# A change to a kernel

A Trainium2 kernel in Tile for eight cores. Each change is traced through the code before it is run; then its result is given, and at the end why.

## The reference

~~~python
import numpy as np
import jax
import jax.numpy as jnp
def _softmax(x, axis=-1):
    return jax.nn.softmax(x, axis=axis)
def _gelu(x):
    return jax.nn.gelu(x, approximate=True)
def _silu(x):
    return jax.nn.silu(x)
def _sigmoid(x):
    return jax.nn.sigmoid(x)
def _layernorm(x, axis=-1, eps=1e-05):
    m = jnp.mean(x, axis=axis, keepdims=True)
    v = jnp.var(x, axis=axis, keepdims=True)
    return (x - m) / jnp.sqrt(v + eps)
def _scatter_add(tgt, idx, src, axis=0):
    return tgt.at[idx].add(src)
def _segment_sum(src, seg, n):
    return jax.ops.segment_sum(src, seg, n)
kernel_name = 'mk_prb_d1_jaxref_r2_24aaca'
def setup_float32(seed: int=0):
    np.random.seed(seed)
    _w = jnp.asarray
    def _L0_attn_setup():
        import jax, jax.numpy as jnp
        import numpy as np
        EMB = 512
        HEADS = 16
        HEAD_DIM = EMB // HEADS
        key = jax.random.key(0)
        ks = jax.random.split(key, 5)
        B, N = (2, 1024)
        x = jax.random.normal(ks[0], (B, N, EMB), dtype=jnp.float32)
        lim_qkv = 1.0 / np.sqrt(EMB)
        qkv_w = jax.random.uniform(ks[1], (3 * EMB, EMB), minval=-lim_qkv, maxval=lim_qkv, dtype=jnp.float32)
        qkv_b = jax.random.uniform(ks[2], (3 * EMB,), minval=-lim_qkv, maxval=lim_qkv, dtype=jnp.float32)
        proj_w = jax.random.uniform(ks[3], (EMB, EMB), minval=-lim_qkv, maxval=lim_qkv, dtype=jnp.float32)
        proj_b = jax.random.uniform(ks[4], (EMB,), minval=-lim_qkv, maxval=lim_qkv, dtype=jnp.float32)
        return {'x': x, 'qkv_w': qkv_w, 'qkv_b': qkv_b, 'proj_w': proj_w, 'proj_b': proj_b}
    _L0_attn_in = _L0_attn_setup()
    def _L0_ffn_setup():
        import jax, jax.numpy as jnp
        import numpy as np
        TOP_K = 2
        key = jax.random.key(0)
        ks = jax.random.split(key, 6)
        B, S, D, E = (8, 2048, 512, 8)
        s = 1.0 / np.sqrt(D)
        return {'x': jax.random.normal(ks[0], (B, S, D), dtype=jnp.float32), 'Wr': jax.random.normal(ks[1], (D, E), dtype=jnp.float32) * s, 'br': jnp.zeros((E,), dtype=jnp.float32), 'W1': jax.random.normal(ks[2], (E, D, D), dtype=jnp.float32) * s, 'b1': jnp.zeros((E, D), dtype=jnp.float32), 'W2': jax.random.normal(ks[3], (E, D, D), dtype=jnp.float32) * s, 'b2': jnp.zeros((E, D), dtype=jnp.float32)}
    _L0_ffn_in = _L0_ffn_setup()
    _d = {'L0_attn_x': _L0_attn_in['x'], 'L0_attn_qkv_w': _L0_attn_in['qkv_w'], 'L0_attn_qkv_b': _L0_attn_in['qkv_b'], 'L0_attn_proj_w': _L0_attn_in['proj_w'], 'L0_attn_proj_b': _L0_attn_in['proj_b'], 'L0_ffn_Wr': _L0_ffn_in['Wr'], 'L0_ffn_br': _L0_ffn_in['br'], 'L0_ffn_W1': _L0_ffn_in['W1'], 'L0_ffn_b1': _L0_ffn_in['b1'], 'L0_ffn_W2': _L0_ffn_in['W2'], 'L0_ffn_b2': _L0_ffn_in['b2']}
    _x0 = _d['L0_attn_x']
    _d['L0_attn_x'] = jax.random.normal(jax.random.fold_in(jax.random.key(0), 1), (4, 2048, 512), dtype=_x0.dtype)
    del _x0
    return _d
def reference_float32(L0_attn_x, L0_attn_qkv_w, L0_attn_qkv_b, L0_attn_proj_w, L0_attn_proj_b, L0_ffn_Wr, L0_ffn_br, L0_ffn_W1, L0_ffn_b1, L0_ffn_W2, L0_ffn_b2):
    def _L0_attn_ref(x, qkv_w, qkv_b, proj_w, proj_b):
        import jax, jax.numpy as jnp
        import numpy as np
        EMB = 512
        HEADS = 16
        HEAD_DIM = EMB // HEADS
        B, N, C = x.shape
        scale = HEAD_DIM ** (-0.5)
        qkv = jnp.einsum('bnc,dc->bnd', x, qkv_w) + qkv_b
        qkv = qkv.reshape(B, N, 3, HEADS, HEAD_DIM).transpose(2, 0, 3, 1, 4)
        q, k, v = (qkv[0], qkv[1], qkv[2])
        attn = jnp.einsum('bhqd,bhkd->bhqk', q, k) * scale
        attn = jax.nn.softmax(attn, axis=-1)
        out = jnp.einsum('bhqk,bhkd->bhqd', attn, v)
        out = out.transpose(0, 2, 1, 3).reshape(B, N, C)
        return jnp.einsum('bnc,dc->bnd', out, proj_w) + proj_b
    def _L0_ffn_ref(x, Wr, br, W1, b1, W2, b2):
        import jax, jax.numpy as jnp
        import numpy as np
        TOP_K = 2
        k = TOP_K
        scores0 = x[:, 0, :] @ Wr + br
        _, idx = jax.lax.top_k(scores0, k)
        W1g, b1g = (W1[idx], b1[idx])
        W2g, b2g = (W2[idx], b2[idx])
        h = jnp.einsum('bsd,bkde->bkse', x, W1g) + b1g[:, :, None, :]
        h = jax.nn.gelu(h, approximate=False)
        o = jnp.einsum('bkse,bkef->bksf', h, W2g) + b2g[:, :, None, :]
        return jnp.sum(o, axis=1) / k
    x = L0_attn_x
    xn = _layernorm(x, axis=-1)
    x = x + _L0_attn_ref(xn, L0_attn_qkv_w, L0_attn_qkv_b, L0_attn_proj_w, L0_attn_proj_b) + _L0_ffn_ref(xn, L0_ffn_Wr, L0_ffn_br, L0_ffn_W1, L0_ffn_b1, L0_ffn_W2, L0_ffn_b2)
    return x
_drawn_inputs = setup_float32
def setup_float32(seed=0):
    import zlib
    import numpy as np
    out = dict(_drawn_inputs(seed))
    spreads = {'L0_ffn_br': (0.0, 0.1), 'L0_ffn_b1': (0.0, 0.1), 'L0_ffn_b2': (0.0, 0.1)}
    factors = {'L0_attn_qkv_w': 3.531, 'L0_attn_qkv_b': 4.175, 'L0_attn_proj_b': 3.037}
    for name, (base, spread) in spreads.items():
        noise = np.random.default_rng([zlib.crc32(name.encode()), seed]).standard_normal(out[name].shape)
        drawn = base * np.exp(spread * noise) if base else spread * noise
        out[name] = jnp.asarray(drawn.astype(out[name].dtype))
    for name, factor in factors.items():
        out[name] = (out[name] * factor).astype(out[name].dtype)
    return out
def setup_inputs():
    return {k: jnp.asarray(v).astype(jnp.bfloat16) for k, v in setup_float32(0).items()}
def reference(**inputs):
    out = reference_float32(**{k: v.astype(jnp.float32) for k, v in inputs.items()})
    return jax.tree.map(lambda v: v.astype(jnp.bfloat16), out)
~~~

## The kernel

This version passes the check below. Lines that stand in the diff are not repeated here, as marked.

~~~python
import concourse.bass as bass
import concourse.tile as tile
from contextlib import ExitStack
from concourse import masks, mybir
F32 = mybir.dt.float32
BF16 = mybir.dt.bfloat16
I32 = mybir.dt.int32
U32 = mybir.dt.uint32
AF = mybir.ActivationFunctionType
# ... lines 10 to 15 stand in the diff
QC = 256
EPS = 1e-5
SCALE = 32 ** -0.5
GAMMA = 70.0
def input_shard_spec():
    return {"L0_attn_x": (("core_a", "core_b"), None, None)}
def kernel(tc: tile.TileContext, ins: dict, outs: list) -> None:
    nc = tc.nc
    ins = {k: v[tuple(slice(None) for _ in v.shape)] for k, v in ins.items()}
    x = ins["L0_attn_x"]
    qkv_w, qkv_b = ins["L0_attn_qkv_w"], ins["L0_attn_qkv_b"]
    proj_w, proj_b = ins["L0_attn_proj_w"], ins["L0_attn_proj_b"]
    Wr, br = ins["L0_ffn_Wr"], ins["L0_ffn_br"]
    W1, b1 = ins["L0_ffn_W1"], ins["L0_ffn_b1"]
    W2, b2 = ins["L0_ffn_W2"], ins["L0_ffn_b2"]
    out = outs[0][:, :, :].flatten_outer_dims()
    pid = nc.sync.partition_id()
    half = pid % 2
# ... lines 34 to 191 stand in the diff
            nc.vector.bn_stats(st6[:], x0r[:])
# ... lines 193 to 205 stand in the diff
            nc.vector.tensor_scalar(t1[:], t1[:], rs[:], None, op0=ALU.mult)
            sc = const.tile([1, 8], F32, name="r_sc")
            nc.vector.tensor_tensor(sc[:], t1[:], brr[:], op=ALU.add)
            mx = const.tile([1, 8], F32, name="r_mx")
            ix = const.tile([1, 8], U32, name="r_ix")
            nc.vector.max(mx[:], sc[:])
            nc.vector.max_index(ix[:], mx[:], sc[:])
            return ix
        w1t = [const.tile([128, 4, D], BF16, name=f"w1_{e}") for e in range(2)]
        w2t = [const.tile([128, 4, D], BF16, name=f"w2_{e}") for e in range(2)]
# ... lines 216 to 355 stand in the diff
~~~

## The check

Each version is built for the chip and then run in the instruction-level simulator with its race detector on. The run must end, and the outputs must be finite and agree with the reference within bounds. A version can fail by a data race, a semaphore race, a deadlock, NaN or inf, wrong values, a read of memory that it has not written, or a refusal by the build. The simulator fills memory that was never written with NaN and refuses most reads of bytes that still belong to an earlier tile. Tile gives a tile its slot at its first write; tiles of one tag take their slots in the order in which the code first writes them, while other ready work may be reordered; a deadlock over slots is found when the kernel is built. The race detector takes semaphore waits and drains, with what follows from them, as order. Queue order serves between TensorE's matmuls and transposes, except in the row-tile case below; on another engine it does not order a compute instruction's write after an earlier compute instruction's read, whatever the distance. It also counts as data races, when nothing orders them, two engines on one PSUM bank and 32-partition quadrant, reads included; two matmuls from different row tiles of one tiling mode into one bank and quadrant; and two Pool instructions in which different Q7 cores both read or both write the same 16 partitions, the cores being counted from each operand's start partition. A wait on an engine's compute instruction covers its earlier compute instructions. Most reads of SBUF or PSUM bytes last written under another tensor's name are refused, padding included.

## Change 1, to the kernel above

~~~diff
--- before.py
+++ after.py
@@ -10,6 +10,8 @@
 ALU = mybir.AluOpType
 AX = mybir.AxisListType
 ACT = mybir.EngineType.Activation
+PE = mybir.EngineType.PE
+DVE = mybir.EngineType.DVE
 PSUM = bass.MemoryType.PSUM
 D = 512
 OWN = 1024
@@ -34,158 +36,149 @@
     base_own = nc.sync.snap(half * OWN)
     base_oth = nc.sync.snap(OWN - half * OWN)
     with ExitStack() as st:
+        st.enter_context(tc.manual_schedule(engines={PE, ACT, DVE}))
         const = st.enter_context(tc.tile_pool(name="const", bufs=1))
-        work = st.enter_context(tc.tile_pool(name="work", bufs=3))
-        pp = st.enter_context(tc.tile_pool(name="pp", bufs=6))
+        work = st.enter_context(tc.tile_pool(name="work", bufs=2))
+        lnp = st.enter_context(tc.tile_pool(name="lnp", bufs=3))
+        pp = st.enter_context(tc.tile_pool(name="pp", bufs=3))
+        pap = st.enter_context(tc.tile_pool(name="pap", bufs=3))
         shp = st.enter_context(tc.tile_pool(name="shp", bufs=1))
         qp = st.enter_context(tc.tile_pool(name="qp", bufs=6))
-        xt = [const.tile([128, 2, D], BF16, name=f"x{i}") for i in range(8)]
-        def load_x(i):
-            base = base_own if i < 4 else base_oth
-            src = x[0, bass.ds(base + (i % 4) * 256, 256), :]
-            nc.sync.dma_start(out=xt[i][:], in_=src.rearrange("(t p) d -> p t d", p=128))
+        xt = [const.tile([128, 2, D], BF16, name=f"x{i}") for i in range(4)]
+        xt += [shp.tile([128, 2, D], BF16, name=f"x{i}", offset=16 * 1024 + (i - 4) * 2048) for i in range(4, 8)]
+        def load_x(eng, i, bases):
+            src = x[0, bass.ds(bases[i // 4] + (i % 4) * 256, 256), :]
+            eng.dma_start(out=xt[i][:], in_=src.rearrange("(t p) d -> p t d", p=128))
         qw_v = qkv_w.rearrange("(b p) d -> p b d", p=128)
         wraw = shp.tile([128, 12, D], BF16, name="wraw", offset=0)
         praw = shp.tile([128, 4, D], BF16, name="praw", offset=12 * 1024)
+        bases = [base_own, base_oth]
+        nc.scalar.dma_start(out=wraw[:, 4, :], in_=qw_v[:, 4, :])
         for i in range(8):
-            load_x(i)
-        for blk in (4, 0, 8):
-            nc.scalar.dma_start(out=wraw[:, blk, :], in_=qw_v[:, blk, :])
+            load_x(nc.sync, i, bases)
+        epst = const.tile([128, 1], F32, name="epst")
+        nc.gpsimd.memset(epst[:], EPS)
+        warm = const.tile([128, 1], F32, name="warm")
+        nc.scalar.activation(warm[:], epst[:], AF.Sqrt)
+        ident = const.tile([128, 128], BF16, name="ident")
+        masks.make_identity(nc, ident[:])
         qb = const.tile([128, 12], BF16, name="qb")
         nc.gpsimd.dma_start(out=qb[:], in_=qkv_b.rearrange("(b p) -> p b", p=128))
+        nc.scalar.dma_start(out=wraw[:, 0, :], in_=qw_v[:, 0, :])
+        nc.sync.dma_start(out=wraw[:, 8, :], in_=qw_v[:, 8, :])
         bvb = const.tile([128, D], BF16, name="bvb")
-        nc.gpsimd.dma_start(out=bvb[:], in_=qkv_b[1024:1536].unsqueeze(0).broadcast_to([128, D]))
+        nc.sync.dma_start(out=bvb[:], in_=qkv_b[1024:1536].unsqueeze(0).broadcast_to([128, D]))
+        x0r = const.tile([1, D], BF16, name="x0r")
+        nc.sync.dma_start(out=x0r[:], in_=x[0, 0:1, :])
+        x0c = const.tile([128, 4], BF16, name="x0c")
+        nc.sync.dma_start(out=x0c[:], in_=x[0, 0, :].rearrange("(k p) -> p k", p=128))
+        wr = const.tile([128, 4, 8], BF16, name="wr")
+        nc.sync.dma_start(out=wr[:], in_=Wr.rearrange("(k p) e -> p k e", p=128))
+        brr = const.tile([1, 8], BF16, name="brr")
+        nc.sync.dma_start(out=brr[:], in_=br.unsqueeze(0))
         for g in range(1, 4):
             for part in range(3):
-                nc.scalar.dma_start(out=wraw[:, part * 4 + g, :], in_=qw_v[:, part * 4 + g, :])
+                nc.sync.dma_start(out=wraw[:, part * 4 + g, :], in_=qw_v[:, part * 4 + g, :])
         nc.sync.dma_start(out=praw[:], in_=proj_w.rearrange("(b p) d -> p b d", p=128))
-        ident = const.tile([128, 128], BF16, name="ident")
-        masks.make_identity(nc, ident[:])
-        identf = const.tile([128, 128], F32, name="identf")
-        nc.vector.tensor_copy(identf[:], ident[:])
+        onesb = const.tile([128, 128], BF16, name="onesb")
+        nc.gpsimd.memset(onesb[:], 1.0)
         halves = const.tile([128, 32], BF16, name="halves")
         nc.gpsimd.memset(halves[:], 0.5)
-        onesb = const.tile([128, 128], BF16, name="onesb")
-        nc.gpsimd.memset(onesb[:], 1.0)
-        onesf = const.tile([4, 128], F32, name="onesf")
-        nc.gpsimd.memset(onesf[:], 1.0)
-        blk4 = const.tile([128, 4], BF16, name="blk4")
-        nc.gpsimd.memset(blk4[:], 0.0)
+        selr = const.tile([128, 128], BF16, name="selr")
+        nc.gpsimd.memset(selr[:], 0.0)
+        blk = const.tile([128, 128], BF16, name="blk")
+        nc.gpsimd.memset(blk[:], 0.0)
         for j in range(4):
-            nc.gpsimd.memset(blk4[32 * j:32 * j + 32, j:j + 1], 1.0)
-        epst = const.tile([128, 1], F32, name="epst")
-        nc.gpsimd.memset(epst[:], EPS)
+            nc.gpsimd.memset(selr[32 * j:32 * j + 1, :], 1.0)
+            nc.gpsimd.memset(blk[32 * j:32 * j + 32, 32 * j:32 * j + 32], 1.0)
+        sel3 = const.tile([3, 128], BF16, name="sel3")
+        nc.gpsimd.memset(sel3[:], 1.0)
+        nc.gpsimd.memset(sel3[0:1, :], 2.0)
         qbf = const.tile([128, 8], F32, name="qbf")
-        nc.vector.tensor_copy(qbf[:], qb[:, 0:8])
         xnT = [const.tile([128, 4, 256], BF16, name=f"xnT{i}") for i in range(8)]
-        xn = {}
-        def ln_pair(i):
-            st6 = work.tile([128, 2, 6], F32, name="st6")
-            mv = work.tile([128, 2, 2], F32, name="mv")
-            sd = work.tile([128, 2], F32, name="sd")
-            rs = work.tile([128, 2], F32, name="rs")
-            nm = work.tile([128, 2], F32, name="nm")
+        xn, mvs, sds = {}, {}, {}
+        def ln_stats(i):
+            st6 = lnp.tile([128, 2, 6], F32, name="st6")
+            mvs[i] = lnp.tile([128, 2, 2], F32, name="mv")
+            sds[i] = lnp.tile([128, 2], F32, name="sd")
             for t in range(2):
                 nc.vector.bn_stats(st6[:, t, :], xt[i][:, t, :])
-                nc.vector.bn_aggr(mv[:, t, :], st6[:, t, :])
-            nc.scalar.activation(sd[:], mv[:, :, 1], AF.Sqrt, bias=epst[:])
-            nc.vector.reciprocal(rs[:], sd[:])
-            nc.vector.scalar_tensor_tensor(nm[:], mv[:, :, 0], -1.0, rs[:], op0=ALU.mult, op1=ALU.mult)
-            xn[i] = work.tile([128, 2, D], BF16, name="xn")
+                nc.vector.bn_aggr(mvs[i][:, t, :], st6[:, t, :])
+            nc.scalar.activation(sds[i][:], mvs[i][:, :, 1], AF.Sqrt, bias=epst[:])
+        def ln_apply(i):
+            rs = lnp.tile([128, 2], F32, name="rs")
+            nm = lnp.tile([128, 2], F32, name="nm")
+            nc.vector.reciprocal(rs[:], sds[i][:])
+            nc.vector.scalar_tensor_tensor(nm[:], mvs[i][:, :, 0], -1.0, rs[:], op0=ALU.mult, op1=ALU.mult)
+            xn[i] = lnp.tile([128, 2, D], BF16, name="xn")
             nc.gpsimd.tensor_scalar(xn[i][:, 0, :], xt[i][:, 0, :], rs[:, 0:1], nm[:, 0:1], op0=ALU.mult, op1=ALU.add)
-            nc.scalar.activation(xn[i][:, 1, :], xt[i][:, 1, :], AF.Identity, bias=nm[:, 1:2], scale=rs[:, 1:2])
-        def transpose_pair(pool, i):
-            ps = pool.tile([128, 4, 256], BF16, name="m")
-            for t in range(2):
+            nc.vector.tensor_scalar(xn[i][:, 1, :], xt[i][:, 1, :], rs[:, 1:2], nm[:, 1:2], op0=ALU.mult, op1=ALU.add)
+        def transpose_pair(ps, i):
+            for t in (1, 0):
                 for k in range(4):
                     nc.tensor.transpose(ps[:, k, t * 128:t * 128 + 128], xn[i][:, t, k * 128:k * 128 + 128], ident[:])
-            nc.scalar.copy(xnT[i][:], ps[:])
+            nc.scalar.copy(xnT[i][:], ps)
         wT = const.tile([128, 12, 4, 128], BF16, name="wT")
         pT = const.tile([128, 4, D], BF16, name="pT")
-        def w_transpose(pool, blks, eng):
-            ps = pool.tile([128, 2, 4, 128], BF16, name="m")
-            for j, blk in enumerate(blks):
+        def w_transpose(ps, blks, cp):
+            ps = ps.rearrange("p (j k c) -> p j k c", j=2, k=4)
+            for j, b in enumerate(blks):
                 for k in range(4):
-                    nc.tensor.transpose(ps[:, j, k, :], wraw[:, blk, k * 128:k * 128 + 128], ident[:])
-            for j, blk in enumerate(blks):
-                (nc.scalar.copy if eng == "a" else nc.vector.tensor_copy)(wT[:, blk], ps[:, j])
-        def p_transpose(pool, k):
-            ps = pool.tile([128, D], BF16, name="m")
-            for b in range(4):
-                nc.tensor.transpose(ps[:, b * 128:b * 128 + 128], praw[:, b, k * 128:k * 128 + 128], ident[:])
-            nc.vector.tensor_copy(pT[:, k, :], ps[:])
-        QT = [[None] * 4 for c in range(4)]
-        CR = [[None] * 4 for c in range(4)]
-        KT = [[const.tile([128, 256], BF16, name=f"KT{g}_{i}") for i in range(8)] for g in range(4)]
-        V = [[const.tile([128, 2, 128], BF16, name=f"V{g}_{i}") for i in range(8)] for g in range(4)]
-        k2s = const.tile([128, 16], F32, name="k2s")
-        def q_proj(pool, c, g):
-            ps = pool.tile([128, QC], F32, name="m")
-            for k in range(4):
-                nc.tensor.matmul(ps[:], wT[:, g, k, :], xnT[c][:, k, :], start=k == 0, stop=k == 3)
-            QT[c][g] = qp.tile([128, QC], BF16, name="QT")
-            nc.vector.tensor_scalar(QT[c][g][:], ps[:], qbf[:, g:g + 1], None, op0=ALU.add)
-        knp = {}
-        def k_proj(pool, g, i):
-            ps = pool.tile([128, 256], F32, name="m")
-            for k in range(4):
-                nc.tensor.matmul(ps[:], wT[:, 4 + g, k, :], xnT[i][:, k, :], start=k == 0, stop=k == 3)
-            nc.vector.tensor_scalar(KT[g][i][:], ps[:], qbf[:, 4 + g:5 + g], None, op0=ALU.add)
-            if i == 0:
-                knp[g] = work.tile([128, 16, 4], F32, name="kn")
-            sq = work.tile([128, 256], BF16, name="sq")
-            nc.gpsimd.tensor_tensor(sq[:], KT[g][i][:], KT[g][i][:], op=ALU.mult)
-            nps = pool.tile([128, 2, 4], F32, name="m")
-            for t in range(2):
-                nc.tensor.matmul(nps[:, t, :], sq[:, t * 128:t * 128 + 128], blk4[:], start=True, stop=True)
-            nc.vector.tensor_copy(knp[g][:, 2 * i:2 * i + 2, :], nps[:])
-        def k_max(pool, g):
-            m4 = work.tile([128, 4], F32, name="m4")
-            nc.vector.tensor_reduce(m4[:], knp[g][:].rearrange("p t h -> p h t"), op=ALU.max, axis=AX.X)
-            tp = pool.tile([4, 128], F32, name="m")
-            nc.tensor.transpose(tp[:], m4[:], identf[:])
-            mm = work.tile([4, 1], F32, name="mm")
-            nc.vector.tensor_reduce(mm[:], tp[:], op=ALU.max, axis=AX.X)
-            dg = work.tile([4, 4], F32, name="dg")
-            nc.vector.tensor_scalar(dg[:], identf[0:4, 0:4], mm[:], SCALE * SCALE, op0=ALU.mult, op1=ALU.mult)
-            bp = pool.tile([128, 4], F32, name="m")
-            nc.tensor.matmul(bp[:], onesf[:], dg[:], start=True, stop=True)
-            nc.vector.tensor_copy(k2s[:, 4 * g:4 * g + 4], bp[:])
-        def q_shift(pool, c, g):
-            sq = work.tile([128, 256], BF16, name="sq")
-            nc.gpsimd.tensor_tensor(sq[:], QT[c][g][:], QT[c][g][:], op=ALU.mult)
-            nps = pool.tile([128, 2, 4], F32, name="m")
-            for t in range(2):
-                nc.tensor.matmul(nps[:, t, :], sq[:, t * 128:t * 128 + 128], blk4[:], start=True, stop=True)
-            b = work.tile([128, 2, 4], F32, name="qn")
-            nc.vector.tensor_tensor(b[:], nps[:], k2s[:, 4 * g:4 * g + 4].unsqueeze(1).broadcast_to([128, 2, 4]), op=ALU.mult)
+                    nc.tensor.transpose(ps[:, j, k, :], wraw[:, b, k * 128:k * 128 + 128], ident[:])
+            for j, b in enumerate(blks):
+                cp(wT[:, b], ps[:, j])
+        def p_transpose(ps, k0):
+            ps = ps.rearrange("p (k c) -> p k c", k=2)
+            for k in range(2):
+                for b in range(4):
+                    nc.tensor.transpose(ps[:, k, b * 128:b * 128 + 128], praw[:, b, (k0 + k) * 128:(k0 + k) * 128 + 128], ident[:])
+            nc.vector.tensor_copy(pT[:, k0:k0 + 2, :], ps)
+        QT, CR, sqq = {}, {}, {}
+        KT = [[const.tile([128, 512], BF16, name=f"KT{g}_{i}") for i in range(4)] for g in range(4)]
+        V = [[const.tile([128, 4, 128], BF16, name=f"V{g}_{i}") for i in range(4)] for g in range(4)]
+        kmx = [const.tile([128, 8], F32, name=f"kmx{g}") for g in range(4)]
+        k2 = [const.tile([128, 1], F32, name=f"k2_{g}") for g in range(4)]
+        sqk = {}
+        def q_proj(ps, c, g):
+            for k in range(4):
+                nc.tensor.matmul(ps, wT[:, g, k, :], xnT[c][:, k, :], start=k == 0, stop=k == 3)
+            QT[c, g] = qp.tile([128, QC], BF16, name="QT")
+            nc.vector.tensor_scalar(QT[c, g][:], ps, qbf[:, g:g + 1], None, op0=ALU.add)
+            sqq[c, g] = work.tile([128, QC], BF16, name="sqq")
+            nc.gpsimd.tensor_tensor(sqq[c, g][:], QT[c, g][:], QT[c, g][:], op=ALU.mult)
+        def q_shift(ps, c, g):
+            nc.tensor.matmul(ps, blk[:], sqq[c, g][:], start=True, stop=True)
+            b = work.tile([128, QC], F32, name="qn")
+            nc.vector.tensor_scalar(b[:], ps, k2[g][:], None, op0=ALU.mult)
             nc.vector.tensor_scalar(b[:].bitcast(I32), b[:].bitcast(I32), 1, None, op0=ALU.logical_shift_right)
             nc.vector.tensor_scalar(b[:].bitcast(I32), b[:].bitcast(I32), float(0x1FC00100), None, op0=ALU.add)
-            ct = work.tile([128, 2, 4, 32], BF16, name="ct")
-            nc.gpsimd.memset(ct[:], 0.0)
-            nc.vector.tensor_scalar(ct[:, :, :, 0], b[:], -1.0 / SCALE, GAMMA / SCALE, op0=ALU.mult, op1=ALU.add)
-            tp = pool.tile([128, QC], BF16, name="m")
-            for t in range(2):
-                nc.tensor.transpose(tp[:, t * 128:t * 128 + 128], ct[:, t].rearrange("p h z -> p (h z)"), ident[:])
-            CR[c][g] = qp.tile([128, QC], BF16, name="CR")
-            nc.vector.tensor_copy(CR[c][g][:], tp[:])
-        def v_proj(pool, g, i):
-            ps = pool.tile([128, 2, 128], F32, name="m")
-            for t in range(2):
+            CR[c, g] = qp.tile([128, QC], BF16, name="CR")
+            nc.vector.tensor_scalar(CR[c, g][:], b[:], -1.01 / SCALE, GAMMA / SCALE, op0=ALU.mult, op1=ALU.add)
+        def k_proj(ps, g, i, on_act=False):
+            for k in range(4):
+                nc.tensor.matmul(ps, wT[:, 4 + g, k, :], xnT[i][:, k, :], start=k == 0, stop=k == 3)
+            dst = KT[g][i // 2][:, (i % 2) * 256:(i % 2) * 256 + 256]
+            if on_act:
+                nc.scalar.activation(dst, ps, AF.Identity, bias=qbf[:, 4 + g:5 + g])
+            else:
+                nc.vector.tensor_scalar(dst, ps, qbf[:, 4 + g:5 + g], None, op0=ALU.add)
+            sqk[g, i] = work.tile([128, 256], BF16, name="sqk", bufs=4)
+            nc.gpsimd.tensor_tensor(sqk[g, i][:], dst, dst, op=ALU.mult)
+        def k_norm(ps, g, i):
+            nc.tensor.matmul(ps, blk[:], sqk[g, i][:], start=True, stop=True)
+            nc.vector.tensor_reduce(kmx[g][:, i:i + 1], ps, op=ALU.max, axis=AX.X)
+        def k_max(g):
+            nc.vector.tensor_reduce(k2[g][:], kmx[g][:], op=ALU.max, axis=AX.X)
+            nc.vector.tensor_scalar(k2[g][:], k2[g][:], SCALE * SCALE, None, op0=ALU.mult)
+        def v_proj(ps, g, i):
+            ps = ps.rearrange("p (t c) -> p t c", t=4)
+            for t in range(4):
                 for k in range(4):
-                    nc.tensor.matmul(ps[:, t, :], xnT[i][:, k, t * 128:t * 128 + 128], wT[:, 8 + g, k, :],
+                    nc.tensor.matmul(ps[:, t, :], xnT[2 * i + t // 2][:, k, (t % 2) * 128:(t % 2) * 128 + 128], wT[:, 8 + g, k, :],
                                      start=k == 0, stop=k == 3)
-            nc.vector.tensor_tensor(V[g][i][:], ps[:], bvb[:, g * 128:g * 128 + 128].unsqueeze(1).broadcast_to([128, 2, 128]),
+            nc.vector.tensor_tensor(V[g][i][:], ps, bvb[:, g * 128:g * 128 + 128].unsqueeze(1).broadcast_to([128, 4, 128]),
                                     op=ALU.add)
-        def routing(pool):
-            x0r = const.tile([1, D], BF16, name="x0r")
-            nc.gpsimd.dma_start(out=x0r[:], in_=x[0, 0:1, :])
-            x0c = const.tile([128, 4], BF16, name="x0c")
-            nc.gpsimd.dma_start(out=x0c[:], in_=x[0, 0, :].rearrange("(k p) -> p k", p=128))
-            wr = const.tile([128, 4, 8], BF16, name="wr")
-            nc.gpsimd.dma_start(out=wr[:], in_=Wr.rearrange("(k p) e -> p k e", p=128))
-            brr = const.tile([1, 8], BF16, name="brr")
-            nc.gpsimd.dma_start(out=brr[:], in_=br.unsqueeze(0))
+        def routing(ps):
             st6 = const.tile([1, 6], F32, name="r_st")
             mv = const.tile([1, 2], F32, name="r_mv")
             rs = const.tile([1, 1], F32, name="r_rs")
@@ -193,13 +186,12 @@
             nc.vector.bn_aggr(mv[:], st6[:])
             nc.scalar.activation(rs[:], mv[:, 1:2], AF.Sqrt, bias=epst[0:1, :])
             nc.vector.reciprocal(rs[:], rs[:])
-            ps = pool.tile([1, 16], F32, name="m")
-            for k in range(4):
-                nc.tensor.matmul(ps[:, 0:8], x0c[:, k:k + 1], wr[:, k, :], start=k == 0, stop=k == 3)
-            for k in range(4):
-                nc.tensor.matmul(ps[:, 8:16], onesb[:, 0:1], wr[:, k, :], start=k == 0, stop=k == 3)
+            for k in range(4):
+                nc.tensor.matmul(ps[0:1, 0:8], x0c[:, k:k + 1], wr[:, k, :], start=k == 0, stop=k == 3)
+            for k in range(4):
+                nc.tensor.matmul(ps[0:1, 8:16], onesb[:, 0:1], wr[:, k, :], start=k == 0, stop=k == 3)
             d = const.tile([1, 16], F32, name="r_d")
-            nc.vector.tensor_copy(d[:], ps[:])
+            nc.vector.tensor_copy(d[:], ps[0:1, 0:16])
             t1 = const.tile([1, 8], F32, name="r_t1")
             nc.vector.tensor_scalar(t1[:], d[:, 8:16], mv[:, 0:1], None, op0=ALU.mult)
             nc.vector.tensor_tensor(t1[:], d[:, 0:8], t1[:], op=ALU.subtract)
@@ -216,140 +208,239 @@
         b1t = [const.tile([128, 4], BF16, name=f"b1_{e}") for e in range(2)]
         b1f = [const.tile([128, 4], F32, name=f"b1f_{e}") for e in range(2)]
         brow = const.tile([3, D], BF16, name="brow")
-        sel3 = const.tile([3, 128], BF16, name="sel3")
         def load_experts(ix):
-            nc.gpsimd.memset(sel3[:], 1.0)
-            nc.gpsimd.memset(sel3[0:1, :], 2.0)
             nc.sync.dma_start(out=brow[0:1, :], in_=proj_b.unsqueeze(0))
+            rr = [nc.sync.value_load(ix[0:1, e:e + 1], min_val=0, max_val=7) for e in range(2)]
             for e in range(2):
-                r = nc.sync.value_load(ix[0:1, e:e + 1], min_val=0, max_val=7)
-                nc.sync.dma_start(out=w1t[e][:], in_=W1[bass.ds(r, 1), :, :].rearrange("o (k p) f -> p (o k) f", p=128))
-                nc.sync.dma_start(out=w2t[e][:], in_=W2[bass.ds(r, 1), :, :].rearrange("o (k p) f -> p (o k) f", p=128))
-                nc.sync.dma_start(out=b1t[e][:], in_=b1[bass.ds(r, 1), :].rearrange("o (k p) -> p (o k)", p=128))
-                nc.sync.dma_start(out=brow[1 + e:2 + e, :], in_=b2[bass.ds(r, 1), :])
+                nc.sync.dma_start(out=w1t[e][:], in_=W1[bass.ds(rr[e], 1), :, :].rearrange("o (k p) f -> p (o k) f", p=128))
+                nc.sync.dma_start(out=b1t[e][:], in_=b1[bass.ds(rr[e], 1), :].rearrange("o (k p) -> p (o k)", p=128))
+            for e in range(2):
+                nc.sync.dma_start(out=w2t[e][:], in_=W2[bass.ds(rr[e], 1), :, :].rearrange("o (k p) f -> p (o k) f", p=128))
+                nc.sync.dma_start(out=brow[1 + e:2 + e, :], in_=b2[bass.ds(rr[e], 1), :])
+        HT = [const.tile([128, 2, 2, 4, 128], BF16, name=f"HT{c}") for c in range(4)]
+        def ffn1(ps, e, h2, c):
+            ps = ps.rearrange("p (h t q) -> p h t q", h=2, t=2)
+            if h2 == 0 and c == 0:
                 nc.vector.tensor_copy(b1f[e][:], b1t[e][:])
-        HT = [const.tile([128, 4, OWN], BF16, name=f"HT{e}") for e in range(2)]
-        def ffn1(pool, e, hb, c):
-            ps = pool.tile([128, 256], F32, name="m")
-            for k in range(4):
-                nc.tensor.matmul(ps[:], w1t[e][:, k, hb * 128:hb * 128 + 128], xnT[c][:, k, :], start=k == 0, stop=k == 3)
-            nc.vector.tensor_scalar(HT[e][:, hb, c * 256:c * 256 + 256], ps[:], b1f[e][:, hb:hb + 1], None, op0=ALU.add)
-        def gelu():
-            for e in range(2):
-                for h in range(2):
-                    sl = HT[e][:, 2 * h:2 * h + 2, :]
-                    nc.scalar.activation(sl, sl, AF.Gelu)
+            for h in range(2):
+                hb = 2 * h2 + h
+                for k in range(4):
+                    nc.tensor.matmul(ps[:, h].rearrange("p t q -> p (t q)"), w1t[e][:, k, hb * 128:hb * 128 + 128], xnT[c][:, k, :],
+                                     start=k == 0, stop=k == 3)
+            for h in range(2):
+                hb = 2 * h2 + h
+                nc.vector.tensor_scalar(HT[c][:, :, e, hb, :], ps[:, h], b1f[e][:, hb:hb + 1], None, op0=ALU.add)
+        def gelu(c):
+            sl = HT[c][:].rearrange("p a b c d -> p (a b c d)")
+            nc.scalar.activation(sl, sl, AF.Gelu)
+        def res(c, t):
+            return HT[c][:, t].rearrange("p a b c -> p (a b c)").bitcast(F32)
+        def ffn2(ps, c, t, part):
+            if part == 0:
+                nc.tensor.matmul(ps, sel3[:], brow[:], start=True, stop=False)
+            for k in range(4):
+                nc.tensor.matmul(ps, HT[c][:, t, part, k, :], w2t[part][:, k, :], start=False, stop=part == 1 and k == 3)
+            if part == 1:
+                nc.vector.scalar_tensor_tensor(res(c, t), ps, 0.5, xt[c][:, t, :], op0=ALU.mult, op1=ALU.add)
         OT = [const.tile([128, 4, QC], BF16, name=f"OT{c}") for c in range(4)]
-        def attn_step(c, g, i, acc):
-            P = []
-            S = [psS.tile([128, 2, 512], F32, name="S") for _ in range(2)]
+        T2 = const.tile([128, QC], F32, name="T2")
+        nc.gpsimd.memset(T2[:], 0.0)
+        Pt, PA, S = {}, {}, {}
+        def qk(n, c, g, i):
+            S[n] = [psS.tile([128, 2, 512], F32, name="S") for _ in range(2)]
             for j in range(4):
                 sl = slice(32 * j, 32 * j + 32)
-                nc.tensor.matmul(S[j // 2][:, j % 2, :].rearrange("p (b q) -> p b q", b=2), onesb[sl, :],
-                                 CR[c][g][sl, :].unsqueeze(1).broadcast_to([32, 2, QC]),
+                nc.tensor.matmul(S[n][j // 2][:, j % 2, :].rearrange("p (b q) -> p b q", b=2), selr[sl, :],
+                                 CR[c, g][sl, :].unsqueeze(1).broadcast_to([32, 2, QC]),
                                  start=True, stop=False, skip_group_check=True)
             for kb in range(2):
                 for j in range(4):
                     sl = slice(32 * j, 32 * j + 32)
-                    nc.tensor.matmul(S[j // 2][:, j % 2, kb * 256:kb * 256 + 256],
-                                     KT[g][i][sl, kb * 128:kb * 128 + 128],
-                                     QT[c][g][sl, :], start=False, stop=True, skip_group_check=True)
+                    o = (i % 2) * 256 + kb * 128
+                    nc.tensor.matmul(S[n][j // 2][:, j % 2, kb * 256:kb * 256 + 256], KT[g][i // 2][sl, o:o + 128],
+                                     QT[c, g][sl, :], start=False, stop=True, skip_group_check=True)
+        def expo(n):
+            Pt[n] = pp.tile([128, 4, 2, QC], BF16, name="P")
             for h in range(2):
-                p = pp.tile([128, 2, 512], BF16, name="P")
-                nc.scalar.activation(p[:], S[h][:], AF.Exp, scale=SCALE)
-                P.append(p)
+                nc.scalar.activation(Pt[n][:, 2 * h:2 * h + 2].rearrange("p j b q -> p j (b q)"), S[n][h][:], AF.Exp, scale=SCALE)
+        def padd(n):
+            PA[n] = pap.tile([128, 4, QC], BF16, name="PA")
+            nc.vector.tensor_tensor(PA[n][:], Pt[n][:, :, 0, :], Pt[n][:, :, 1, :], op=ALU.add)
+        def av(n, g, i, acc):
             for kb in range(2):
-                first, last = i == 0 and kb == 0, i == 7 and kb == 1
                 for j in range(4):
-                    rhs = P[j // 2][:, j % 2, kb * 256:kb * 256 + 256]
-                    nc.tensor.matmul(acc[32 * j:32 * j + 32, 0:256], V[g][i][:, kb, 32 * j:32 * j + 32], rhs,
-                                     start=first, stop=last, skip_group_check=True)
-                for j in range(4):
-                    rhs = P[j // 2][:, j % 2, kb * 256:kb * 256 + 256]
-                    nc.tensor.matmul(acc[32 * j:32 * j + 32, 256:512], halves[:], rhs,
-                                     start=False, stop=last, skip_group_check=True)
-        def attn_end(c, g, acc):
-            rec = work.tile([128, 256], F32, name="rec")
-            nc.vector.reciprocal(rec[:], acc[:, 256:512])
-            nc.vector.tensor_tensor(OT[c][:, g, :], acc[:, 0:256], rec[:], op=ALU.mult)
-        def chunk_out(pool, c):
-            mine = work.tile([128, 2, D], BF16, name="mine")
-            for t in range(2):
-                ps = pool.tile([128, D], F32, name="m")
-                tok = slice(t * 128, t * 128 + 128)
-                n = 0
-                for e in range(2):
-                    for k in range(4):
-                        nc.tensor.matmul(ps[:], HT[e][:, k, c * 256 + t * 128:c * 256 + t * 128 + 128], w2t[e][:, k, :],
-                                         start=n == 0, stop=False)
-                        n += 1
-                nc.tensor.matmul(ps[:], sel3[:], brow[:], start=False, stop=False)
-                for k in range(4):
-                    nc.tensor.matmul(ps[:], OT[c][:, k, tok], pT[:, k, :], start=False, stop=k == 3)
-                nc.vector.scalar_tensor_tensor(mine[:, t, :], ps[:], 0.5, xt[c][:, t, :], op0=ALU.mult, op1=ALU.add)
+                    nc.tensor.matmul(acc[32 * j:32 * j + 32, 0:256], V[g][i // 2][:, (i % 2) * 2 + kb, 32 * j:32 * j + 32],
+                                     Pt[n][:, j, kb, :], start=i == 0 and kb == 0, stop=i == 7 and kb == 1, skip_group_check=True)
+        def sums(n, i, acc):
+            for j in range(4):
+                nc.tensor.matmul(acc[32 * j:32 * j + 32, 256:512], halves[:], PA[n][:, j, :],
+                                 start=False, stop=i == 7, skip_group_check=True)
+        def attn_end(c, g, acc, last=False):
+            asb = work.tile([128, 2, QC], F32, name="asb")
+            rec = work.tile([128, QC], F32, name="rec")
+            nc.vector.tensor_scalar(asb[:, 1, :], acc[:, 256:512], 1e-36, None, op0=ALU.max)
+            nc.vector.tensor_copy(asb[:, 0, :], acc[:, 0:256])
+            for h in range(2):
+                sl = slice(h * 128, h * 128 + 128)
+                nc.vector.reciprocal(rec[:, sl], asb[:, 1, sl])
+                (nc.vector if last else nc.gpsimd).tensor_tensor(OT[c][:, g, sl], asb[:, 0, sl], rec[:, sl], op=ALU.mult)
+            nc.gpsimd.tensor_tensor(T2[:], T2[:], rec[:], op=ALU.add)
+        mine = {}
+        def proj(ps, c, t):
+            if t == 0:
+                mine[c] = work.tile([128, 2, D], BF16, name="mine")
+            for k in range(4):
+                nc.tensor.matmul(ps, OT[c][:, k, t * 128:t * 128 + 128], pT[:, k, :], start=k == 0, stop=k == 3)
+            nc.vector.scalar_tensor_tensor(mine[c][:, t, :], ps, 0.5, res(c, t), op0=ALU.mult, op1=ALU.add)
+        def emit_out(c):
             ev = shp.tile([128, 8, 2 * D], BF16, name=f"ev{c}", offset=(c % 2) * 16 * 1024)
             with tc.collective(replica_groups=[list(range(8))], shared_outs=[ev[:]], sems=1) as cc:
                 (recv,) = cc.sems
-                inc = cc.remote_dma_broadcast_einops(ev[:], mine[:].rearrange("p t d -> p (t d)"), remote_sem=recv,
+                inc = cc.remote_dma_broadcast_einops(ev[:], mine[c][:].rearrange("p t d -> p (t d)"), remote_sem=recv,
                                                      repeat="R p f -> S p R f")
                 cc.wait_inc(recv, inc, acquire=[ev[:]])
             for r in range(8):
                 dst = out[r * OWN + c * 256:r * OWN + c * 256 + 256, :].rearrange("(t p) d -> p t d", p=128)
                 nc.sync.dma_start(out=dst, in_=ev[:, r, :].rearrange("p (t d) -> p t d", t=2))
-        with tc.tile_pool(name="ps0", bufs=8, space=PSUM) as ps0:
-            for i in range(8):
-                ln_pair(i)
+        with tc.tile_pool(name="ps0", bufs=2, space=PSUM) as ps0:
+            def pt_():
+                return ps0.tile([128, 4, 256], BF16, name="xT")
+            def pw_():
+                return ps0.tile([128, 1024], BF16, name="wT", bufs=1)
+            def pk_():
+                return ps0.tile([128, 256], F32, name="K")
+            def pn_():
+                return ps0.tile([128, 256], F32, name="N")
+            qbc = nc.vector.tensor_copy
+            w_transpose(pw_()[:], [4], nc.scalar.copy)
+            for i in range(11):
+                if i < 8:
+                    ln_stats(i)
                 if i == 0:
-                    w_transpose(ps0, [4, 0], "v")
-                transpose_pair(ps0, i)
-                k_proj(ps0, 0, i)
-                if i == 0:
-                    q_proj(ps0, 0, 0)
-                    w_transpose(ps0, [8], "v")
-                v_proj(ps0, 0, i)
-            ix = routing(ps0)
-            k_max(ps0, 0)
-            q_shift(ps0, 0, 0)
+                    qbc(qbf[:], qb[:, 0:8])
+                if 1 <= i < 9:
+                    ln_apply(i - 1)
+                    transpose_pair(pt_()[:], i - 1)
+                if i == 2:
+                    w_transpose(pw_()[:], [0], nc.scalar.copy)
+                    q_proj(pn_()[:], 0, 0)
+                if 2 <= i < 10:
+                    k_proj(pk_()[:], 0, i - 2, on_act=True)
+                if 3 <= i:
+                    k_norm(pn_()[:], 0, i - 3)
+            k_max(0)
+            q_shift(pn_()[:], 0, 0)
+            w_transpose(pw_()[:], [8, 1], nc.scalar.copy)
+            rt = ps0.tile([1, 512], F32, name="R", bufs=1)
+            ix = routing(rt[:])
+            nc.scalar.activation(warm[:], epst[:], AF.Exp)
             load_experts(ix)
         psS = st.enter_context(tc.tile_pool(name="psS", bufs=3, space=PSUM, reuse_waits="tile"))
-        psA = st.enter_context(tc.tile_pool(name="psA", bufs=1, space=PSUM, reuse_waits="tile"))
-        psM = st.enter_context(tc.tile_pool(name="psM", bufs=1, space=PSUM, reuse_waits="tile"))
-        with tc.manual_schedule(engines={ACT}):
-            for c in range(4):
-                for g in range(4):
-                    u = c * 4 + g
-                    acc = psA.tile([128, 512], F32, name="acc")
-                    for i in range(8):
-                        attn_step(c, g, i, acc)
-                    attn_end(c, g, acc)
-                    if u < 3:
-                        w_transpose(psM, [g + 1, 5 + g], "v")
-                        w_transpose(psM, [9 + g], "v")
-                        for i in range(8):
-                            k_proj(psM, g + 1, i)
-                        k_max(psM, g + 1)
-                        q_proj(psM, 0, g + 1)
-                        q_shift(psM, 0, g + 1)
-                        for i in range(8):
-                            v_proj(psM, g + 1, i)
-                    elif u < 15:
-                        nu = u + 1
-                        q_proj(psM, nu // 4, nu % 4)
-                        q_shift(psM, nu // 4, nu % 4)
-                    if 3 <= u <= 6:
-                        e, h2 = (u - 3) // 2, (u - 3) % 2
-                        for hb in (2 * h2, 2 * h2 + 1):
-                            for c_ in range(4):
-                                ffn1(psM, e, hb, c_)
-                    if u == 3:
-                        for k in range(4):
-                            p_transpose(psM, k)
-                    if u == 7:
-                        gelu()
-                        chunk_out(psM, 0)
-                    if u == 8:
-                        chunk_out(psM, 1)
-                    if u == 11:
-                        chunk_out(psM, 2)
-                    if u == 15:
-                        chunk_out(psM, 3)
+        psB = st.enter_context(tc.tile_pool(name="psB", bufs=1, space=PSUM, reuse_waits="tile"))
+        bank = [psB.tile([128, 512], F32, name=f"bk{i}") for i in range(2)]
+        work_q = []
+        def add(cost, due, fn, *a):
+            work_q.append((cost, due, fn, a))
+        def f32(bk, n=512):
+            return bk[:, 0:n]
+        def h_w(bk, blks):
+            w_transpose(bk[:].bitcast(BF16), blks, nc.vector.tensor_copy)
+        def h_k(bk, g, i):
+            k_proj(bk[:, 0:256], g, 2 * i)
+            k_proj(bk[:, 256:512], g, 2 * i + 1)
+        def h_n(bk, g, i):
+            k_norm(bk[:, 0:256], g, 2 * i)
+            k_norm(bk[:, 256:512], g, 2 * i + 1)
+            if i == 3:
+                k_max(g)
+        def h_q(bk, c, g):
+            q_proj(bk[:, 0:256], c, g)
+        def h_s(bk, c, g):
+            q_shift(bk[:, 0:256], c, g)
+        def h_p(bk, k0):
+            p_transpose(bk[:].bitcast(BF16), k0)
+        def add_q(c, g):
+            due = g * 4 + c
+            add(530, due, h_q, c, g)
+            add(130, due, h_s, c, g)
+        def h_f(fn):
+            return lambda bk, *a: fn(bk[:], *a)
+        f1 = [(e, h2, c) for e in range(2) for h2 in range(2) for c in range(4)]
+        for i in range(4):
+            add(1050, 0, h_f(v_proj), 0, i)
+        add_q(1, 0)
+        for g in range(4):
+            if g < 3:
+                add(530, 4 * g + 2, h_w, [4 + g + 1] if g == 0 else [4 + g + 1, g + 1])
+                for i in range(4):
+                    add(1050, 4 * g + 4, h_k, g + 1, i)
+                    if i == 1 and g < 4:
+                        add_q(2, g)
+                    if i >= 1:
+                        add(260, 4 * g + 4, h_n, g + 1, i - 1)
+                add_q(3, g)
+                add(260, 4 * g + 4, h_n, g + 1, 3)
+                add_q(0, g + 1)
+                add(260, 4 * g + 4, h_w, [8 + g + 1])
+                for i in range(4):
+                    add(1050, 4 * g + 4, h_f(v_proj), g + 1, i)
+                add_q(1, g + 1)
+            for e, h2, c in f1[:6 if g == 0 else 10]:
+                add(1050, 4 * g + 4, h_f(ffn1), e, h2, c)
+            f1 = f1[6 if g == 0 else 10:]
+            if g == 1:
+                add(530, 8, h_p, 0)
+                add(530, 8, h_p, 2)
+            if g == 3:
+                add_q(2, 3)
+                add_q(3, 3)
+        N = 128
+        order = [(c, g, i) for g in range(4) for c in range(4) for i in range(8)]
+        acc_of = lambda n: bank[(n // 8) % 2]
+        qk(0, *order[0])
+        credit = 0
+        work_q.sort(key=lambda w: w[1])
+        def run_item(u, i):
+            cost, due, fn, a = work_q.pop(0)
+            fn(bank[(u + (i != 0)) % 2], *a)
+            return cost
+        for n in range(N + 2):
+            u, i = n // 8, n % 8
+            if n == 64:
+                for c in range(4):
+                    gelu(c)
+                for c in range(4):
+                    for t in range(2):
+                        for part in range(2):
+                            add(1050 + 260 * (part == 0), 12 + c, h_f(ffn2), c, t, part)
+                work_q.sort(key=lambda w: w[1])
+            if n < N:
+                expo(n)
+            if 1 <= n <= N:
+                padd(n - 1)
+                av(n - 1, order[n - 1][1], order[n - 1][2], acc_of(n - 1))
+            if n >= 2:
+                sums(n - 2, order[n - 2][2], acc_of(n - 2))
+                if order[n - 2][2] == 7:
+                    c, g, _ = order[n - 2]
+                    attn_end(c, g, acc_of(n - 2), last=n - 2 == N - 1)
+                    if g == 3:
+                        if c < 3:
+                            work_q[0:0] = [(1050, 0, h_f(proj), (c, 0)), (1050, 0, h_f(proj), (c, 1)), (0, 0, lambda bk, c: emit_out(c), (c,))]
+            if n < N:
+                credit = min(credit + 620, 1200)
+                if i != 1:
+                    m = 0
+                    while work_q and m < 2 and (credit > 0 or work_q[0][1] <= u or (i == 7 and work_q[0][1] <= u + 1)):
+                        credit -= run_item(u, i)
+                        m += 1
+                if i == 7:
+                    while work_q and work_q[0][1] <= u + 1:
+                        credit -= run_item(u, i)
+            if n + 1 < N:
+                qk(n + 1, *order[n + 1])
+        while work_q:
+            run_item(N // 8 - 1, 7)
+        for t in range(2):
+            proj(bank[t][:], 3, t)
+        emit_out(3)
~~~

### Trace

1. Hunks in order.
   - PE and DVE aliases are added.
   - `manual_schedule` now covers PE, ACT and DVE for the whole kernel. New pools `lnp`, `pap`; `work` bufs 2, `pp` bufs 3. x4 to x7 move into `shp` at 16 to 24 KiB. Most loads move to `nc.sync`. New constants `selr`, `blk`; `sel3` moves up. LN is split into stats and apply. Projections take a PSUM view; K norms use `blk`; KT and V become 512-key tiles.
   - Routing takes a passed `R` tile, and its DMAs move up.
   - Experts: HT per chunk, `ffn1`, `gelu(c)`, `ffn2` in two parts with `res` written over HT. Attention is split into qk, expo, padd, av, sums, end. Two fixed banks `bk0`, `bk1` carry both accumulators and helper work from `work_q`.

2. Space. PSUM, first phase: xT 2, wT 1, K 2, N 2, R 1 = 8 banks. Second: psS 3 slots of 2 banks = 6, bk0 and bk1 = 2, total 8. SBUF, main parts in KiB: const xt 8, xnT 16, wT 12, pT 4, KT 16, V 16, experts 16, HT 16, OT 8, T2/bvb/brow/x0r 4, small about 3 = 119; work 15; lnp about 7; pp 12; pap 6; shp 32; qp 6. That is about 197 against roughly 208 usable, so it fits.

3. Do accumulators and helper work collide in a bank? `acc_of` gives `bank[(n // 8) % 2]`; helpers use `bank[(u + (i != 0)) % 2]`. At n=8u (i=0) av and sums still serve unit u-1 in the other bank, and the helper takes bank u%2, unused until av(8u) at n=8u+1. At i=1 `attn_end` of u-1 runs and `if i != 1` bars helpers. From i=2 helpers take bank (u-1)%2, already evacuated by `asb`. No helper falls inside an open accumulation.

4. Written bits. `av` has `start=i == 0 and kb == 0`, one per 32-partition column quadrant. It clears that quadrant's bits for the whole 2 KiB bank, as the Trainium skill says of a first matmul. `sums` of i=0 comes one trip later with `start=False`, finds columns 256:512 clear and overwrites, then adds. `av` i=1 has no start. `k_proj` pairs, `v_proj` and `ffn1` finish one group before the next start.

5. `ffn2` part 0 opens a sum, and part 1, a separate item, must continue it. Can the bank change or another item slip between? Costs must be run. Everything due by 8 sums to 23370 (due to 4) + 660 + 1190 + 660 + 21920 = 47800. Credit given through n=63 is 39680, and the flush at u=7, i=7 forces due ≤ 8, leaving -8120. No clamp at 1200 bites before that.
   - n=71: q(1,2) is forced, leaving -3820. n=78: `h_w`, -10. n=79: q_proj and shift (2,2), -50. n=80: (3,2), -90. n=82: two `h_k`, -950. n=84: `h_n`, `h_k`, -1020. n=86: `h_n`, -40. n=87: `h_k`, -470. n=88: `h_n`, -110. n=90: `h_n` and q_proj(0,3), 340. n=91: shift and `h_w`, 570. n=92: two v_proj, -910. n=94: v_proj, -720.
   - n=95: -100, u=11, i=7: due 12 forces the last v_proj and `ffn2(0,0,0)`, then the flush runs the other three in the same trip, all in bank 0. Credit is -5870.
   - n=103: -910; due 13 forces q(1,3), then all four of c=1. n=111 does c=2 and n=119 does c=3 likewise, credit being deeply negative before each.
   Every pair stays in one trip and bank.

6. `work_q[0:0]` inserts proj at n=105, 113 and 121, when the head is the next q item or the queue is empty, never part 1. Both proj run at n=106, emit at 107; `res(0, t)` dates from n=95. `res` overwrites `HT[c][:, t]` only after part 1 reads it: 2·4·128 bf16 is 512 fp32. `gelu` at n=64 follows every `ffn1`, due ≤ 8.

7. First reads. V: n=0 runs v_proj 0 and 1 (due 0 forces the second), n=2 runs 2 and 3; av(0) at n=1 needs V[0][0], av(4) at n=5 needs V[0][2]. QT and CR of the next unit are forced by `work_q[0][1] <= u + 1` before `qk(n + 1)`. `q_shift(0, g+1)` is queued after `h_n(...,3)` with `k_max`, same due, stable sort. wT[1] comes from the prologue, 2 and 3 with `h_w`, and 9 to 11 before their v_proj.

8. Slots in a fixed order: does any allocation wait for a later release? S has three slots: at qk(n+1) the second S reuses S[n][0], whose `expo(n)` is already emitted. P and PA live two trips with three slots. `sqk` has four: two `h_k` fill them, `h_n` 0 empties two before `h_k` 2. QT has six: (3,1), the eighth, is written at n=40 and replaces (1,0), finished at unit 1; (2,1), the seventh, at n=39 replaces (0,0). No wait points forward. `mine` has two, with two-unit spacing.

9. Row tiles. `selr[sl, :]` and KT use row tile j, writing `S[j // 2][:, j % 2]`, so each j has its own bank; a slot returns only after ACT's read. `av` uses all 128 rows with separate column quadrants.

10. Pool. `memset(selr[32 * j:32 * j + 1, :])` follows a full memset, and for j = 1 to 3 different Q7 cores write partition 32j. The Trainium skill warns that consecutive Pool instructions do not order the cores. Same tile, overlapping bytes: Tile tracks the write-after-write and generates the semaphores, so the wait exists. The same holds for `blk`. Pool touches no PSUM: what it reads, such as `xt`, `rs`, `nm`, QT, KT, `asb`, `rec` and T2, is in SBUF.

11. Values. `blk` gives each head's norm on its 32 rows; `selr` takes row 32j only, so CR enters once. `halves` 0.5 doubles OT, and proj takes 0.5; `sel3` 2,1,1 times 0.5 gives proj_b plus the mean b2. The 1e-36 floor keeps `rec` at most 1e36, and 16 additions into T2 stay finite. Exponents are shifted by at most about 70, in fp32 and bf16 range.

12. `ev0` covers wraw and praw, whose last reads precede n=92; `ev1` covers x4 to x7, read only in LN. Declaring `shared_outs=[ev[:]]` leaves the reuse to the collective, and `acquire` precedes the output DMAs.

13. Forecast: a pass. The riskiest access is `ffn2` part 1 continuing part 0's bank; the flush `while work_q and work_q[0][1] <= u + 1` closes it with the counts of step 5. The residue is how the builder treats overlapping `shp` offsets and the three-engine manual order.

Verdict before the run: it passes the check (chance of passing: 73 in 100).

### Result

The version passed the check.

## Why change 1 passed

A near version gave wrong values:

~~~text
AssertionError: relative error 9.364869e+35 > 2e-2
assert 9.364869364961661e+35 < 0.02
~~~

From that version to this one:

~~~diff
--- before.py
+++ after.py
@@ -401,7 +401,7 @@
         credit = 0
         work_q.sort(key=lambda w: w[1])
-        def run_item(u):
+        def run_item(u, i):
             cost, due, fn, a = work_q.pop(0)
-            fn(bank[(u + 1) % 2], *a)
+            fn(bank[(u + (i != 0)) % 2], *a)
             return cost
         for n in range(N + 2):
@@ -433,13 +433,13 @@
                     m = 0
                     while work_q and m < 2 and (credit > 0 or work_q[0][1] <= u or (i == 7 and work_q[0][1] <= u + 1)):
-                        credit -= run_item(u)
+                        credit -= run_item(u, i)
                         m += 1
                 if i == 7:
                     while work_q and work_q[0][1] <= u + 1:
-                        credit -= run_item(u)
+                        credit -= run_item(u, i)
             if n + 1 < N:
                 qk(n + 1, *order[n + 1])
         while work_q:
-            run_item(N // 8 - 1)
+            run_item(N // 8 - 1, 7)
         for t in range(2):
             proj(bank[t][:], 3, t)
~~~

The easiest place to break is the first trip of each unit, where helper work shares two banks with the accumulators. At n = 8u the order is `av(n - 1)` and `sums(n - 2)` for unit u-1, then a helper. `sums(8u-1)` and `attn_end` come only at n = 8u+1. So bank (u-1)%2 still holds an unfinished sum, while bank u%2 is idle until `av` of the new unit starts there at 8u+1.

`fn(bank[(u + (i != 0)) % 2], *a)` takes bank u%2 at i = 0 and the other bank from i = 2, after the evacuation. `if i != 1` bars the trip between.

The near version used `bank[(u + 1) % 2]` always, which at i = 0 is unit u-1's bank. By the code's credits, `q_proj` for (2,0) runs at n = 8 and a full-width `v_proj` at n = 24. Their `start` overwrites accumulator columns; by the Trainium skill it also clears the written bits of the whole bank in those quadrants, with no error raised. All of this is ordered through one tile, so only the values are wrong.

The message's 9.36e35 is the size of 1 over the floor `1e-36`. That fits a denominator held at the floor, but which helper left it there is not shown. After a `v_proj` the last `sums` adds only onto columns 384:512, because the last `start` of `v_proj` has cleared the bits of 256:384 and those are overwritten.

On a chip. No chip run of this version is shown, and a pass in the simulator leaves that open.

The trace in hindsight. The forecast was right. Step 3 decided it: it placed the i = 0 helper in the bank not yet used and the later ones after `asb`, which is exactly the line the near version lacks. It did not spell out that `sums(8u-1)` is still to come at 8u+1. Step 13 named the `ffn2` pair as riskiest instead; the counts of step 5 recount correctly (47800, -8120 at n=63, -5870 at n=95). The pass settles the two doubts left open, the overlapping `shp` offsets and the three-engine manual order, for the build and simulator. Step 12 left the reuse of `ev` to the collective's own handling and traced no wait; of tiles placed by offset that overlap, Tile makes each first write wait for the last use of the tiles written earlier on its bytes.

To carry over. When helper matmuls borrow an accumulator's PSUM bank in a software pipeline, list for each trip the accumulating matmuls and evacuation still to be issued for that bank, especially the trip where the unit index has advanced but the delayed sums have not.
